# A change to a kernel

A Trainium2 kernel in Tile. Each change is traced through the code before it is run; then its result is given, and at the end why.

## The inputs

From the reference program:

~~~python
kernel_name = 'mk_macaron_d1_jaxref_r4_a65c74'
~~~

The reference program's inputs, by name, type and shape:

~~~text
L0_attn_x: float32 [8, 1024, 256]
L0_attn_gamma_h: float32 [256]
L0_attn_wq_h: float32 [256, 512]
L0_attn_wkv_h: float32 [256, 1024]
L0_attn_wo_h: float32 [512, 256]
L0_attn_ln_g: float32 [256]
L0_attn_ln_b: float32 [256]
L0_attn_wqkv_l: float32 [256, 1536]
L0_attn_wo_l: float32 [512, 256]
L0_attn_rt_q: float32 [256]
L0_attn_rt_kv: float32 [256]
L0_ffn_router_w: float32 [256, 8]
L0_ffn_router_b: float32 [8]
L0_ffn_W1: float32 [8, 256, 128]
L0_ffn_b1: float32 [8, 128]
L0_ffn_W2: float32 [8, 128, 256]
L0_ffn_b2: float32 [8, 256]
~~~

## The kernel

This version passes the check below. Lines that stand in the diff are not repeated here, as marked.

~~~python
# ... lines 1 to 3 stand in the diff
from concourse import mybir
from concourse.bass import ts
from concourse.masks import make_identity
# ... lines 7 to 16 stand in the diff
KD = D // P
E, FE = 8, 128
H, DH, W = 8, 64, 64
INNER = H * DH
KI = INNER // P
NSEL = 256
HALF = 512
NPAD = N + 2 * W
# ... lines 25 to 30 stand in the diff
    tc: tile.TileContext,
    x: bass.AP,
    gamma_h: bass.AP,
    wq_h: bass.AP,
    wkv_h: bass.AP,
    wo_h: bass.AP,
    ln_g: bass.AP,
    ln_b: bass.AP,
    wqkv_l: bass.AP,
    wo_l: bass.AP,
    rt: bass.AP,
    router_w: bass.AP,
    router_b: bass.AP,
    w1: bass.AP,
    b1: bass.AP,
    w2: bass.AP,
    b2: bass.AP,
    out: bass.AP,
# ... lines 49 to 100 stand in the diff
    nc.gpsimd.affine_select(
        out=later,
        in_=later,
        compare_op=ALU.is_gt,
        fill=0.0,
        base=0,
# ... lines 107 to 133 stand in the diff
    def evict(dst, src):
        flip[0] ^= 1
        if flip[0]:
            nc.vector.tensor_copy(dst, src)
        else:
# ... lines 139 to 144 stand in the diff
        ve = two.tile([P, NT], F32, tag="ve", name=f"ve_{n}")
        rstd = two.tile([P, NT], F32, tag="rstd", name=f"rstd_{n}")
        for t in range(NT):
            nc.vector.bn_stats(st[:, t, :], src[:, t, :])
            nc.vector.bn_aggr(mv[:, t, :], st[:, t, :])
        nc.vector.tensor_scalar_add(ve, mv[:, :, 1], EPS)
        nc.gpsimd.tensor_tensor(rstd, ve, mhalf, op=ALU.pow)
        return mv, rstd
    def normalise(dst, src, mv, rstd, t):
# ... lines 154 to 287 stand in the diff
            for j in range(2):
                if mask is not None:
                    nc.tensor.matmul(
                        sim[:, j, :, :], half, mask, start=True, stop=False
                    )
                r = slice(j * DH, (j + 1) * DH)
                for c in range(2):
                    nc.tensor.matmul(
                        sim[:, j, c, :],
                        qT[r, 2 * g + c, q0 : q0 + P],
                        kT[r, 2 * g + c, k0 : k0 + 2 * P],
                        start=(mask is None),
                        stop=(mask is None or c == 1),
                    )
            nmax = three.tile([P, 4], F32, tag="nmax", name=f"nmax_{n}_{g}")
            nc.vector.tensor_reduce(
                nmax.rearrange("p (c j) -> p c j", c=2),
                sim.rearrange("p j c k -> p c j k"),
                axis=AX.X,
                op=ALU.max,
                negate=True,
            )
            a = two.tile([P, 4, 2 * P], F32, tag="a", name=f"a_{n}_{g}")
            asum = three.tile([P, 4], F32, tag="asum", name=f"asum_{n}_{g}")
# ... lines 312 to 318 stand in the diff
                        bias=nmax[:, i : i + 1],
                        accum_out=asum[:, i : i + 1],
                    )
            nc.vector.reciprocal(asum, asum)
            aT = []
            for kc in range(2):
                pa = bank(f"pa_{n}_{g}_{kc}")
                for i in range(4):
                    nc.tensor.transpose(pa[:, ts(i, P)], a[:, i, ts(kc, P)], ident)
                at = two.tile([P, 4, P], F32, tag=f"at{kc}", name=f"at_{n}_{g}_{kc}")
                evict(at.rearrange("p i q -> p (i q)"), pa)
                aT.append(at)
            for i in range(4):
                hh = slice((4 * g + i) * DH, (4 * g + i + 1) * DH)
                for kc in range(2):
                    nc.tensor.matmul(
                        pav[:, hh],
                        aT[kc][:, i, :],
                        v(kc)[:, hh],
                        start=(kc == 0),
                        stop=(kc == 1),
                    )
            quad = slice(4 * g * DH, 4 * (g + 1) * DH)
            nc.vector.tensor_tensor(
                lo[:, quad].rearrange("p (i d) -> p i d", d=DH),
                pav[:, quad].rearrange("p (i d) -> p i d", d=DH),
                asum.unsqueeze(2).to_broadcast([P, 4, DH]),
                op=ALU.mult,
            )
# ... lines 348 to 361 stand in the diff
                    1.0,
                    rt_sb[:, r, :],
                    op0=ALU.mult,
                    op1=ALU.mult,
                    accum_out=sc[:, r, t : t + 1],
                )
        n2 = two.tile([P, NT], F32, tag="n2", name=f"n2_{n}")
        nc.vector.tensor_tensor(n2, mv[:, :, 0], mv[:, :, 0], op=ALU.mult)
        nc.vector.tensor_tensor(n2, n2, mv[:, :, 1], op=ALU.add)
        nc.vector.tensor_scalar(n2, n2, float(D), 1e-24, op0=ALU.mult, op1=ALU.max)
        rn = two.tile([P, NT], F32, tag="rn", name=f"rn_{n}")
        nc.gpsimd.tensor_tensor(rn, n2, mhalf, op=ALU.pow)
        for t in range(NT):
            nc.vector.tensor_scalar_mul(x1[:, t, :], x1[:, t, :], rn[:, t : t + 1])
        rbuf = big.tile([P, BIG], F32, tag="big", name=f"rbuf_{n}")
        for r in range(2):
            for hf in range(2):
                pr = bank(f"pr_{n}_{r}_{hf}")
                for i in range(4):
                    t = 4 * hf + i
                    nc.tensor.matmul(
                        pr[:, ts(i, P)],
                        sc[:, r, t : t + 1].to_broadcast([P, P]),
                        ident,
                        start=True,
                        stop=True,
                    )
                evict(rbuf[:, r * N + hf * HALF : r * N + (hf + 1) * HALF], pr)
        above = two.tile([P, 2, NT], F32, tag="above", name=f"above_{n}")
        tied = two.tile([P, 2, NT], F32, tag="tied", name=f"tied_{n}")
        for r in (1, 0):
            row = rbuf[:, r * N : (r + 1) * N]
            for t in range(NT):
                s = sc[:, r, t : t + 1]
                j1 = two.tile([P, N], BF16, tag="cmp", name=f"cmp1_{n}_{r}_{t}")
                nc.vector.tensor_scalar(
                    j1,
                    row,
                    s,
                    0.0,
                    op0=ALU.is_gt,
                    op1=ALU.add,
                    accum_out=above[:, r, t : t + 1],
                )
                j2 = two.tile([P, N], BF16, tag="cmp", name=f"cmp2_{n}_{r}_{t}")
                nc.vector.scalar_tensor_tensor(
                    j2[:, t * P :],
                    row[:, t * P :],
                    s,
                    later[:, : N - t * P],
                    op0=ALU.is_equal,
                    op1=ALU.mult,
                    accum_out=tied[:, r, t : t + 1],
                )
        rank = two.tile([P, 2, NT], F32, tag="rank", name=f"rank_{n}")
        nc.vector.tensor_tensor(rank, above, tied, op=ALU.add)
        hbuf = big.tile([P, BIG], F32, tag="big", name=f"hbuf_{n}")
        zT = hbuf[:, :1024].rearrange("p (r k c) -> p r k c", r=2, k=KD)
        hqT = hbuf[:, 1024:2048].rearrange("p (c q) -> p c q", c=KI)
        hkT = hbuf[:, 2048:3072].rearrange("p (c q) -> p c q", c=KI)
        hv = hbuf[:, 3072:4096].rearrange("p (c i) -> p c i", c=2)
        hot = {}
        for r in (1, 0):
            hot[r] = rbuf[:, r * 2048 : (r + 1) * 2048].rearrange("p (t j) -> p t j", t=NT)
            for t in range(NT):
                nc.vector.tensor_scalar(
                    hot[r][:, t, :], iota_s, rank[:, r, t : t + 1], None, op0=ALU.is_equal
                )
            for k in range(KD):
                pz = bank(f"pz_{n}_{r}_{k}")
                for t in range(NT):
                    nc.tensor.matmul(
                        pz[:, :NSEL],
                        x1[:, t, ts(k, P)],
                        hot[r][:, t, :],
                        start=(t == 0),
                        stop=(t == NT - 1),
                    )
                nc.vector.tensor_scalar_mul(
                    zT[:, r, k, :], pz[:, :NSEL], gam16[:, k : k + 1]
                )
        hotT = one.tile([P, 2, N], F32, tag="hotT", name=f"hotT_{n}")
        for jc in range(2):
            for hf in range(2):
                pp = bank(f"pp_{n}_{jc}_{hf}")
                for i in range(4):
                    nc.tensor.transpose(
                        pp[:, ts(i, P)], hot[0][:, 4 * hf + i, ts(jc, P)], ident
                    )
                evict(hotT[:, jc, ts(hf, HALF)], pp)
        for c in range(KI):
            pq = bank(f"pq_{n}_{c}")
            for k in range(KD):
                nc.tensor.matmul(
                    pq[:, :NSEL],
                    wq_sb[:, k, ts(c, P)],
                    zT[:, 0, k, :],
                    start=(k == 0),
                    stop=(k == KD - 1),
                )
            nc.scalar.mul(hqT[:, c, :], pq[:, :NSEL], DH**-0.5)
            pk = bank(f"pk_{n}_{c}")
            for k in range(KD):
                nc.tensor.matmul(
                    pk[:, :NSEL],
                    wkv_sb[:, k, ts(c, P)],
                    zT[:, 1, k, :],
                    start=(k == 0),
                    stop=(k == KD - 1),
                )
            nc.vector.tensor_copy(hkT[:, c, :], pk[:, :NSEL])
        for jc in range(2):
            pv = bank(f"pv_{n}_{jc}")
            for k in range(KD):
                nc.tensor.matmul(
                    pv,
                    zT[:, 1, k, ts(jc, P)],
                    wkv_sb[:, k, INNER:],
                    start=(k == 0),
                    stop=(k == KD - 1),
                )
            evict(hv[:, jc, :], pv)
        ho = one.tile([P, 2, D], F32, tag="ho", name=f"ho_{n}")
        for qt in range(2):
            loT = attend(
                hqT, qt * P, hkT, 0, lambda kc: hv[:, kc, :], None, f"{n}h{qt}"
            )
            pho = bank(f"pho_{n}_{qt}")
            for c in range(KI):
                nc.tensor.matmul(
                    pho[:, :D],
                    loT[:, c, :],
                    woh_sb[:, c, :],
                    start=(c == 0),
                    stop=(c == KI - 1),
# ... lines 497 to 509 stand in the diff
        ho, hotT = heavy(x1, mv, n)
        v = big.tile([P, BIG], F32, tag="big", name=f"v_{n}")
        v = v.rearrange("p (s i) -> p s i", i=INNER)
        kT = big.tile([P, BIG], F32, tag="big", name=f"kT_{n}")
        kT = kT.rearrange("p (c m) -> p c m", c=KI)
        qT = big.tile([P, BIG], F32, tag="big", name=f"qT_{n}")
        qT = qT[:, : KI * N].rearrange("p (c m) -> p c m", c=KI)
        for s in range(NT + 1):
            pv = bank(f"lv_{n}_{s}")
            for k in range(KD):
                nc.tensor.matmul(
                    pv,
                    xT[:, k, ts(s, P)],
                    wqkv_sb[:, k, 2 * INNER :],
                    start=(k == 0),
                    stop=(k == KD - 1),
                )
            evict(v[:, s, :], pv)
        KC = NPAD // 3
        for c in range(KI):
            for m in range(3):
                pk = bank(f"lk_{n}_{c}_{m}")
                for k in range(KD):
                    nc.tensor.matmul(
                        pk[:, :KC],
                        wqkv_sb[:, k, INNER + c * P : INNER + (c + 1) * P],
                        xT[:, k, ts(m, KC)],
                        start=(k == 0),
                        stop=(k == KD - 1),
                    )
                evict(kT[:, c, ts(m, KC)], pk[:, :KC])
            for hf in range(2):
                pq = bank(f"lq_{n}_{c}_{hf}")
                for k in range(KD):
                    nc.tensor.matmul(
                        pq,
                        wqkv_sb[:, k, ts(c, P)],
                        xT[:, k, W + hf * HALF : W + (hf + 1) * HALF],
                        start=(k == 0),
# ... lines 549 to 554 stand in the diff
                qT,
                t * P,
# ... lines 557 to 563 stand in the diff
            for c in range(KI):
                nc.tensor.matmul(
                    po[:, :D], loT[:, c, :], wol_sb[:, c, :], start=(c == 0), stop=False
                )
            for jc in range(2):
                nc.tensor.matmul(
                    po[:, :D],
                    hotT[:, jc, ts(t, P)],
                    ho[:, jc, :],
# ... lines 573 to 589 stand in the diff
    from concourse.bass_utils import run_bass_kernel_spmd
    def rows(a):
        a = np.asarray(a)
        return a.reshape(-1, P, a.shape[-1]).transpose(1, 0, 2)
    def column(a):
        return np.asarray(a).reshape(-1, P).T
    at = {k[len("L0_attn_") :]: v for k, v in inputs.items() if k.startswith("L0_attn_")}
    ff = {k[len("L0_ffn_") :]: v for k, v in inputs.items() if k.startswith("L0_ffn_")}
    given = {
        "x": at["x"],
        "gamma_h": column(at["gamma_h"]),
        "wq_h": rows(at["wq_h"]),
        "wkv_h": rows(at["wkv_h"]),
        "wo_h": rows(at["wo_h"]),
        "ln_g": column(at["ln_g"]),
        "ln_b": column(at["ln_b"]),
        "wqkv_l": rows(at["wqkv_l"]),
        "wo_l": rows(at["wo_l"]),
        "rt": np.stack([np.asarray(at["rt_q"]), np.asarray(at["rt_kv"])]),
        "router_w": rows(ff["router_w"]),
        "router_b": ff["router_b"],
        "w1": np.asarray(ff["W1"]).reshape(E, KD, P, FE).transpose(2, 1, 0, 3),
        "b1": np.asarray(ff["b1"]).T,
        "w2": np.asarray(ff["W2"]).transpose(1, 0, 2),
        "b2": ff["b2"],
    }
    nc = bacc.Bacc("TRN2", target_bir_lowering=False, num_devices=1)
    arrays, args = {}, []
    for name, a in given.items():
        a = np.ascontiguousarray(a)
        arrays[f"in_{name}"] = a
        args.append(
            nc.dram_tensor(f"in_{name}", a.shape, mybir.dt.from_np(a.dtype), kind="ExternalInput").ap()
        )
    args.append(nc.dram_tensor("out_x", (B, N, D), F32, kind="ExternalOutput").ap())
    with tile.TileContext(nc) as tc:
        macaron(tc, *args)
    r = run_bass_kernel_spmd(nc, [arrays], core_ids=[0])
    return r.results[0]["out_x"]
~~~

## The check

Each version is built for the chip and then run in the instruction-level simulator with its race detector on. The run must end, and the outputs must be finite and agree with the reference within bounds. A version can fail by a data race, a semaphore race, a deadlock, NaN or inf, wrong values, a read of memory that it has not written, or a refusal by the build. The simulator fills memory that was never written with NaN and refuses most reads of bytes that still belong to an earlier tile. Tile gives a tile its slot at its first write; tiles of one tag take their slots in the order in which the code first writes them, while other ready work may be reordered; a deadlock over slots is found when the kernel is built.

## Change 1, to the kernel above

~~~diff
--- before.py
+++ after.py
@@ -1,3 +1,4 @@
+import math
 from contextlib import ExitStack
 import concourse.bass as bass
 import concourse.tile as tile
@@ -7,10 +8,15 @@
 from concourse._compat import with_exitstack
 F32 = mybir.dt.float32
 BF16 = mybir.dt.bfloat16
+I32 = mybir.dt.int32
 AF = mybir.ActivationFunctionType
 ALU = mybir.AluOpType
 AX = mybir.AxisListType
 PSUM = bass.MemoryType.PSUM
+DRAM = bass.MemoryType.DRAM
+SP = mybir.EngineType.SP
+SYNC = mybir.DependencyInfo(mybir.DependencyClass.Sync, mybir.DependencyReason.DATA)
+ISSUE = mybir.DependencyInfo(mybir.DependencyClass.NoSync, mybir.DependencyReason.DATA)
 P = 128
 B, N, D = 8, 1024, 256
 NT = N // P
@@ -25,6 +31,10 @@
 BIG = 4608
 EPS = 1e-5
 MASKED = -(2.0**100)
+G = 2
+GT = G * NT
+NS = 40
+WROW = KD * FE + D + 1
 @with_exitstack
 def macaron(
     ctx: ExitStack,
@@ -49,52 +59,57 @@
 ):
     nc = tc.nc
     cons = ctx.enter_context(tc.tile_pool(name="cons", bufs=1))
-    hpool = ctx.enter_context(tc.tile_pool(name="h", bufs=2))
+    rows = ctx.enter_context(tc.tile_pool(name="rows", bufs=2))
     big = ctx.enter_context(tc.tile_pool(name="big", bufs=3))
     one = ctx.enter_context(tc.tile_pool(name="one", bufs=1))
     two = ctx.enter_context(tc.tile_pool(name="two", bufs=2))
     three = ctx.enter_context(tc.tile_pool(name="three", bufs=3))
     psim = ctx.enter_context(tc.tile_pool(name="psim", bufs=2, space=PSUM))
     pmm = ctx.enter_context(tc.tile_pool(name="pmm", bufs=4, space=PSUM))
-    def load_h(b):
-        h = hpool.tile([P, NT, D], F32, tag="h", name=f"h{b}")
-        src = x[b].rearrange("(t p) d -> p t d", p=P)
-        for i in range(2):
-            nc.sync.dma_start(out=h[:, ts(i, NT // 2), :], in_=src[:, ts(i, NT // 2), :])
-        return h
-    h_next = load_h(0)
+    dram = ctx.enter_context(tc.tile_pool(name="dram", bufs=1, space=DRAM))
+    slots = ctx.enter_context(tc.tile_pool(name="slots", bufs=3, space=DRAM))
+    h_a = dram.tile([B, N, D], F32, tag="h_a", name="h_a")
+    h_b = dram.tile([B, N, D], F32, tag="h_b", name="h_b")
+    wpk = dram.tile([E, P, WROW], F32, tag="wpk", name="wpk")
+    by_slot = [dram.tile([NS * P, D], F32, tag=f"xs{i}", name=f"xs{i}") for i in range(2)]
+    def by_tile(src, b):
+        return src[b].rearrange("(t p) d -> p t d", p=P)
     def load(src, name):
         t = cons.tile(list(src.shape), F32, tag=name, name=name)
         nc.scalar.dma_start(out=t, in_=src)
         return t
     rw_sb = load(router_w, "rw_sb")
-    b1_sb = load(b1, "b1_sb")
-    b2_sb = load(b2, "b2_sb")
     rb_sb = cons.tile([P, E], F32, tag="rb_sb", name="rb_sb")
     nc.scalar.dma_start(out=rb_sb, in_=router_b.partition_broadcast(P))
-    w1_sb = load(w1, "w1_sb")
-    w2_sb = load(w2, "w2_sb")
-    rt_sb = cons.tile([P, 2, D], F32, tag="rt_sb", name="rt_sb")
-    nc.scalar.dma_start(out=rt_sb, in_=rt.partition_broadcast(P))
-    lng_sb = load(ln_g, "lng_sb")
-    lnb_sb = load(ln_b, "lnb_sb")
-    gam_sb = load(gamma_h, "gam_sb")
-    wq_sb = load(wq_h, "wq_sb")
-    wkv_sb = load(wkv_h, "wkv_sb")
-    woh_sb = load(wo_h, "woh_sb")
-    wqkv_sb = load(wqkv_l, "wqkv_sb")
-    wol_sb = load(wo_l, "wol_sb")
+    wpk_p = wpk.rearrange("e p c -> p e c")
+    for k in range(KD):
+        nc.scalar.dma_start(out=wpk_p[:, :, ts(k, FE)], in_=w1[:, k, :, :])
+    nc.scalar.dma_start(out=wpk_p[:, :, KD * FE : KD * FE + D], in_=w2)
+    with nc.allow_non_contiguous_dma(reason="one bias for each expert and feature"):
+        nc.scalar.dma_start(out=wpk_p[:, :, WROW - 1], in_=b1)
+    zero = cons.tile([P, D], F32, tag="zero", name="zero")
+    nc.vector.memset(zero, 0.0)
+    for xs in by_slot:
+        nc.sync.dma_start(
+            out=xs.rearrange("(i p) d -> p i d", p=P),
+            in_=zero.unsqueeze(1).to_broadcast([P, NS, D]),
+        )
     ident = cons.tile([P, P], F32, tag="ident", name="ident")
     make_identity(nc, ident)
     mhalf = cons.tile([P, NT], F32, tag="mhalf", name="mhalf")
     nc.gpsimd.memset(mhalf, -0.5)
-    iota_s = cons.tile([P, NSEL], F32, tag="iota_s", name="iota_s")
-    nc.gpsimd.iota(
-        iota_s,
-        pattern=[[1, NSEL]],
+    econst = cons.tile([P, GT], F32, tag="econst", name="econst")
+    nc.gpsimd.memset(econst, math.e)
+    lower = cons.tile([P, E, E], F32, tag="lower", name="lower")
+    nc.gpsimd.memset(lower, 1.0)
+    nc.gpsimd.affine_select(
+        out=lower,
+        in_=lower,
+        compare_op=ALU.is_gt,
+        fill=0.0,
         base=0,
+        pattern=[[1, E], [-1, E]],
         channel_multiplier=0,
-        allow_small_or_imprecise_dtypes=True,
     )
     later = cons.tile([P, N], BF16, tag="later", name="later")
     nc.gpsimd.memset(later, 1.0)
@@ -107,27 +122,66 @@
         pattern=[[1, N]],
         channel_multiplier=-1,
     )
-    lower = cons.tile([P, E, E], F32, tag="lower", name="lower")
-    nc.gpsimd.memset(lower, 1.0)
-    nc.gpsimd.affine_select(
-        out=lower,
-        in_=lower,
-        compare_op=ALU.is_gt,
-        fill=0.0,
+    ones = cons.tile([P, P], F32, tag="ones", name="ones")
+    nc.gpsimd.memset(ones, 1.0)
+    ones_b = cons.tile([P, P], BF16, tag="ones_b", name="ones_b")
+    nc.gpsimd.memset(ones_b, 1.0)
+    first = cons.tile([P, NS], F32, tag="first", name="first")
+    nc.gpsimd.iota(
+        first,
+        pattern=[[P, NS]],
         base=0,
-        pattern=[[1, E], [-1, E]],
         channel_multiplier=0,
+        allow_small_or_imprecise_dtypes=True,
+    )
+    b2_sb = cons.tile([96, D], F32, tag="b2_sb", name="b2_sb")
+    nc.vector.memset(b2_sb, 0.0)
+    expert = cons.tile([96, 1], F32, tag="expert", name="expert")
+    nc.gpsimd.memset(expert, -1.0)
+    for i in range(3):
+        nc.scalar.dma_start(out=b2_sb[32 * i : 32 * i + E, :], in_=b2)
+        nc.gpsimd.iota(
+            expert[32 * i : 32 * i + 32, :],
+            pattern=[[0, 1]],
+            base=0,
+            channel_multiplier=1,
+            allow_small_or_imprecise_dtypes=True,
+        )
+    b2_part = cons.tile([96, D], BF16, tag="b2_part", name="b2_part")
+    b2_s = cons.tile([96, D], BF16, tag="b2_s", name="b2_s")
+    nc.vector.tensor_copy(b2_s, b2_sb)
+    for i in range(1, 3):
+        nc.vector.tensor_copy(b2_part, b2_sb)
+        nc.vector.tensor_tensor(b2_sb, b2_sb, b2_part, op=ALU.subtract)
+        nc.vector.tensor_copy(b2_s[32 * i : 32 * i + 32, :], b2_sb[32 * i : 32 * i + 32, :])
+    rt_sb = cons.tile([P, 2, D], F32, tag="rt_sb", name="rt_sb")
+    nc.scalar.dma_start(out=rt_sb, in_=rt.partition_broadcast(P))
+    lng_sb = load(ln_g, "lng_sb")
+    lnb_sb = load(ln_b, "lnb_sb")
+    gam_sb = load(gamma_h, "gam_sb")
+    wq_sb = load(wq_h, "wq_sb")
+    wkv_sb = load(wkv_h, "wkv_sb")
+    woh_sb = load(wo_h, "woh_sb")
+    wqkv_sb = load(wqkv_l, "wqkv_sb")
+    wol_sb = load(wo_l, "wol_sb")
+    iota_s = cons.tile([P, NSEL], F32, tag="iota_s", name="iota_s")
+    nc.gpsimd.iota(
+        iota_s,
+        pattern=[[1, NSEL]],
+        base=0,
+        channel_multiplier=0,
+        allow_small_or_imprecise_dtypes=True,
     )
     half = cons.tile([P, P], BF16, tag="half", name="half")
     nc.gpsimd.memset(half, 0.0)
     nc.gpsimd.memset(half[0:1, 0:W], 1.0)
     nc.gpsimd.memset(half[32:33, W : 2 * W], 1.0)
-    wmask = cons.tile([P, 3, 2, 4 * W], BF16, tag="wmask", name="wmask")
+    wmask = cons.tile([P, 3, 4 * W], BF16, tag="wmask", name="wmask")
     nc.gpsimd.memset(wmask, 0.0)
-    nc.gpsimd.memset(wmask[0:1, :, :, 3 * W :], MASKED)
-    nc.gpsimd.memset(wmask[0:1, 0, :, 0:W], MASKED)
-    nc.gpsimd.memset(wmask[32:33, :, :, 0:W], MASKED)
-    nc.gpsimd.memset(wmask[32:33, 2, :, 3 * W :], MASKED)
+    nc.gpsimd.memset(wmask[0:1, :, 3 * W :], MASKED)
+    nc.gpsimd.memset(wmask[0:1, 0, 0:W], MASKED)
+    nc.gpsimd.memset(wmask[32:33, :, 0:W], MASKED)
+    nc.gpsimd.memset(wmask[32:33, 2, 3 * W :], MASKED)
     gam16 = cons.tile([P, KD], F32, tag="gam16", name="gam16")
     nc.vector.tensor_scalar_mul(gam16, gam_sb, D**0.5)
     flip = [0]
@@ -139,6 +193,13 @@
             nc.scalar.copy(dst, src)
     def bank(name):
         return pmm.tile([P, HALF], F32, tag="mm", name=name)
+    last_of = {AF.Exp: None, AF.Gelu: None}
+    def activate(dst, src, func, **kw):
+        i = nc.scalar.activation(dst, src, func, **kw).ins
+        before = last_of[AF.Gelu if func == AF.Exp else AF.Exp]
+        if before is not None:
+            tc.add_manual_dep(i, before.name, ISSUE, reason="tables take turns")
+        last_of[func] = i
     def stats(src, n):
         st = two.tile([P, NT, 6], F32, tag="st", name=f"st_{n}")
         mv = two.tile([P, NT, 2], F32, tag="mv", name=f"mv_{n}")
@@ -154,134 +215,248 @@
         nc.vector.tensor_scalar(
             dst, src, mv[:, t, 0:1], rstd[:, t : t + 1], op0=ALU.subtract, op1=ALU.mult
         )
-    def normalised_T(src, mv, rstd, n, affine):
+    def logits(y, lg, s, n):
+        mv, rstd = stats(y, n)
+        pl = bank(f"pl_{n}")
+        for hf in range(2):
+            pt = [bank(f"pt_{n}_{hf}_{k}") for k in range(KD)]
+            for i in range(4):
+                t = 4 * hf + i
+                normalise(y[:, t, :], y[:, t, :], mv, rstd, t)
+                for k in range(KD):
+                    nc.tensor.transpose(pt[k][:, ts(i, P)], y[:, t, ts(k, P)], ident)
+            yT = one.tile([P, KD, HALF], F32, tag="yTf", name=f"yTf_{n}_{hf}")
+            for k in range(KD):
+                evict(yT[:, k, :], pt[k])
+            for i in range(4):
+                t = 4 * hf + i
+                for k in range(KD):
+                    nc.tensor.matmul(
+                        pl[:, ts(t, E)],
+                        yT[:, k, ts(i, P)],
+                        rw_sb[:, k, :],
+                        start=(k == 0),
+                        stop=(k == KD - 1),
+                    )
+        nc.vector.tensor_tensor(
+            lg[:, ts(s, NT), :],
+            pl[:, : NT * E].rearrange("p (t e) -> p t e", e=E),
+            rb_sb.unsqueeze(1).to_broadcast([P, NT, E]),
+            op=ALU.add,
+        )
+    def plan(lg, n):
+        rank = one.tile([P, GT, E], F32, tag="erank", name=f"erank_{n}")
+        for s in range(G):
+            ls = lg[:, ts(s, NT), :]
+            mine = ls.unsqueeze(3).to_broadcast([P, NT, E, E])
+            other = ls.unsqueeze(2).to_broadcast([P, NT, E, E])
+            gt = two.tile([P, NT, E, E], F32, tag="cmp", name=f"gt_{n}_{s}")
+            eq = two.tile([P, NT, E, E], F32, tag="cmp", name=f"eq_{n}_{s}")
+            nc.vector.tensor_tensor(gt, other, mine, op=ALU.is_gt)
+            nc.vector.tensor_tensor(eq, other, mine, op=ALU.is_equal)
+            nc.vector.tensor_tensor(
+                eq, eq, lower.unsqueeze(1).to_broadcast([P, NT, E, E]), op=ALU.mult
+            )
+            nc.vector.tensor_tensor(gt, gt, eq, op=ALU.add)
+            nc.vector.tensor_reduce(rank[:, ts(s, NT), :], gt, axis=AX.X, op=ALU.add)
+        chosen = one.tile([P, GT, E], BF16, tag="chosen", name=f"chosen_{n}")
+        nc.vector.tensor_scalar(chosen, rank, 2.0, None, op0=ALU.is_lt)
+        pc = bank(f"pc_{n}")
+        nc.tensor.matmul(
+            pc[:, :P], later[:, :P], chosen.rearrange("p t e -> p (t e)"), start=True, stop=True
+        )
+        nc.tensor.matmul(
+            pc[:, P : 2 * P], ones_b, chosen.rearrange("p t e -> p (t e)"), start=True, stop=True
+        )
+        cnt = one.tile([P, E, GT], F32, tag="cnt", name=f"cnt_{n}")
+        nc.vector.tensor_copy(cnt, pc[:, P : 2 * P].rearrange("p (t e) -> p e t", e=E))
+        upto = one.tile([P, E, GT], F32, tag="upto", name=f"upto_{n}")
+        nc.vector.tensor_tensor_scan(
+            upto.rearrange("p e t -> p (e t)"),
+            ones,
+            cnt.rearrange("p e t -> p (e t)"),
+            0.0,
+            op0=ALU.mult,
+            op1=ALU.add,
+        )
+        tot = one.tile([P, E], F32, tag="tot", name=f"tot_{n}")
+        nc.vector.tensor_reduce(tot, cnt, axis=AX.X, op=ALU.add)
+        pad_i = one.tile([P, E], I32, tag="pad_i", name=f"pad_i_{n}")
+        nc.vector.tensor_scalar_add(pad_i, tot, float(P - 1))
+        nc.vector.tensor_single_scalar(pad_i, pad_i, -P, op=ALU.bitwise_and)
+        pad = one.tile([P, E], F32, tag="pad", name=f"pad_{n}")
+        nc.vector.tensor_copy(pad, pad_i)
+        end = one.tile([P, E], F32, tag="end", name=f"end_{n}")
+        nc.vector.tensor_tensor_scan(end, ones[:, :E], pad, 0.0, op0=ALU.mult, op1=ALU.add)
+        off = one.tile([P, E], F32, tag="off", name=f"off_{n}")
+        nc.vector.tensor_tensor(off, end, pad, op=ALU.subtract)
+        nc.vector.tensor_tensor(off, off, tot, op=ALU.add)
+        nc.vector.tensor_tensor(off, off, upto[:, :, GT - 1], op=ALU.subtract)
+        nc.vector.tensor_tensor(upto, upto, cnt, op=ALU.subtract)
+        nc.vector.tensor_tensor(
+            upto, upto, off.unsqueeze(2).to_broadcast([P, E, GT]), op=ALU.add
+        )
+        slot = one.tile([P, GT, E], F32, tag="slot", name=f"slot_{n}")
+        nc.vector.tensor_tensor(
+            slot,
+            pc[:, :P].rearrange("p (t e) -> p t e", e=E),
+            upto.rearrange("p e t -> p t e"),
+            op=ALU.add,
+        )
+        at, best = [], None
+        for c in range(2):
+            mine = one.tile([P, GT, E], F32, tag="mine", name=f"mine_{n}_{c}")
+            nc.vector.tensor_scalar(mine, rank, float(c), None, op0=ALU.is_equal)
+            took = one.tile([P, GT, E], F32, tag="took", name=f"took_{n}_{c}")
+            nc.vector.tensor_tensor(took, mine, slot, op=ALU.mult)
+            at_f = one.tile([P, GT], F32, tag="at_f", name=f"at_f_{n}_{c}")
+            nc.vector.tensor_reduce(at_f, took, axis=AX.X, op=ALU.add)
+            at_i = three.tile([P, GT], I32, tag=f"at{c}_i", name=f"at{c}_i_{n}")
+            nc.vector.tensor_copy(at_i, at_f)
+            at.append(at_i)
+            nc.vector.tensor_tensor(took, mine, lg, op=ALU.mult)
+            l = one.tile([P, GT], F32, tag=f"best{c}", name=f"best{c}_{n}")
+            nc.vector.tensor_reduce(l, took, axis=AX.X, op=ALU.add)
+            best = l if c == 0 else (best, l)
+        e = one.tile([P, GT], F32, tag="gexp", name=f"gexp_{n}")
+        nc.vector.tensor_tensor(e, best[1], best[0], op=ALU.subtract)
+        ex = one.tile([P, GT], F32, tag="gex", name=f"gex_{n}")
+        nc.gpsimd.tensor_tensor(ex, econst, e, op=ALU.pow)
+        gate = [
+            three.tile([P, GT], F32, tag=f"gate{c}", name=f"gate{c}_{n}") for c in range(2)
+        ]
+        nc.vector.tensor_scalar(e, ex, 1.0, 2.0, op0=ALU.add, op1=ALU.mult)
+        nc.vector.reciprocal(gate[0], e)
+        nc.vector.tensor_tensor(gate[1], gate[0], ex, op=ALU.mult)
+        cmp = two.tile([P, NS, E], F32, tag="cmp", name=f"ends_{n}")
+        nc.vector.tensor_tensor(
+            cmp,
+            end.unsqueeze(1).to_broadcast([P, NS, E]),
+            first.unsqueeze(2).to_broadcast([P, NS, E]),
+            op=ALU.is_le,
+        )
+        te = one.tile([P, NS], F32, tag="te", name=f"te_{n}")
+        nc.vector.tensor_reduce(te, cmp, axis=AX.X, op=ALU.add)
+        nc.vector.tensor_scalar_min(te, te, float(E - 1))
+        te_i = two.tile([1, NS], I32, tag="te_i", name=f"te_i_{n}")
+        nc.vector.tensor_copy(te_i, te[0:1, :])
+        sel = two.tile([96, NS], BF16, tag="sel", name=f"sel_{n}")
+        nc.vector.tensor_scalar(sel, te[:96, :], expert, None, op0=ALU.is_equal)
+        return at, gate, te_i, sel
+    def route(ys, lg, xs, n):
+        at, gate, te_i, sel = plan(lg, n)
+        sent = []
+        for t in range(GT):
+            for c in range(2):
+                i = nc.gpsimd.indirect_dma_start(
+                    xs,
+                    bass.IndirectOffsetOnAxis(ap=at[c][:, t : t + 1], axis=0),
+                    ys[t // NT][:, t % NT, :],
+                    None,
+                    bounds_check=NS * P - 1,
+                ).ins
+                if sent:
+                    tc.declare_no_dep(i, group=f"sent_{n}", reason="no two tokens share a slot")
+                    tc.add_manual_dep(i, sent[0].name, ISSUE, reason="which waits for readers")
+                tc.add_to_no_dep_group(f"sent_{n}", i)
+                sent.append(i)
+        return at, gate, te_i, sel, xs, sent
+    def experts(routed, n):
+        _, _, te_i, sel, xs, sent = routed
+        ys = slots.tile([NS * P, D], F32, tag="ys", name=f"ys_{n}")
+        for j in range(NS // 2):
+            m = f"{n}_{j}"
+            xp = three.tile([P, 2, D], F32, tag="xp", name=f"xp_{m}")
+            rows = slice(2 * j * P, 2 * (j + 1) * P)
+            i = nc.sync.dma_start(out=xp, in_=xs[rows, :].rearrange("(i p) d -> p i d", p=P)).ins
+            for s in sent:
+                tc.add_manual_dep(i, s.name, SYNC, reason="all rows are in their slots")
+            wt = two.tile([P, 2, WROW], F32, tag="wt", name=f"wt_{m}")
+            for i in range(2):
+                v = nc.values_load(
+                    te_i[0:1, 2 * j + i : 2 * j + i + 1], engines=[SP], min_val=0, max_val=E - 1
+                )
+                nc.sync.dma_start(
+                    out=wt[:, i, :],
+                    in_=wpk[bass.ds(v, 1), :, :].rearrange("e p c -> (e p) c"),
+                )
+            pt = bank(f"pt_{m}")
+            for i in range(2):
+                for k in range(KD):
+                    nc.tensor.transpose(pt[:, ts(2 * i + k, P)], xp[:, i, ts(k, P)], ident)
+            xT = two.tile([P, 2, KD, P], F32, tag="xT", name=f"xT_{m}")
+            evict(xT.rearrange("p i k c -> p (i k c)"), pt)
+            ph = bank(f"ph_{m}")
+            act = two.tile([P, 2, P], F32, tag="act", name=f"act_{m}")
+            for i in range(2):
+                for k in range(KD):
+                    nc.tensor.matmul(
+                        ph[:, ts(i, P)],
+                        wt[:, i, ts(k, FE)],
+                        xT[:, i, k, :],
+                        start=(k == 0),
+                        stop=(k == KD - 1),
+                    )
+                activate(
+                    act[:, i, :], ph[:, ts(i, P)], AF.Gelu, bias=wt[:, i, WROW - 1 : WROW]
+                )
+            po = bank(f"po_{m}")
+            for i in range(2):
+                nc.tensor.matmul(
+                    po[:, ts(i, D)],
+                    sel[:, 2 * j + i : 2 * j + i + 1].to_broadcast([96, P]),
+                    b2_s,
+                    start=True,
+                    stop=False,
+                )
+                nc.tensor.matmul(
+                    po[:, ts(i, D)],
+                    act[:, i, :],
+                    wt[:, i, KD * FE : KD * FE + D],
+                    start=False,
+                    stop=True,
+                )
+            yp = two.tile([P, 2, D], F32, tag="yp", name=f"yp_{m}")
+            evict(yp.rearrange("p i d -> p (i d)"), po)
+            nc.sync.dma_start(out=ys[rows, :].rearrange("(i p) d -> p i d", p=P), in_=yp)
+        return ys
+    def combine(dst, routed, ys, s, t, n):
+        at, gate = routed[:2]
+        for c in range(2):
+            col = slice(s * NT + t, s * NT + t + 1)
+            got = two.tile([P, D], F32, tag=f"got{c}", name=f"got{c}_{n}_{t}")
+            nc.gpsimd.indirect_dma_start(
+                got,
+                None,
+                ys,
+                bass.IndirectOffsetOnAxis(ap=at[c][:, col], axis=0),
+                bounds_check=NS * P - 1,
+            )
+            nc.vector.scalar_tensor_tensor(
+                dst, got, gate[c][:, col], dst, op0=ALU.mult, op1=ALU.add
+            )
+    def normalised_T(src, mv, rstd, n):
         yT = one.tile([P, KD, NPAD], F32, tag="yT", name=f"yT_{n}")
         for hf in range(2):
             pt = [bank(f"pt_{n}_{hf}_{k}") for k in range(KD)]
             for i in range(4):
                 t = 4 * hf + i
-                y = three.tile([P, D], F32, tag="y", name=f"y_{n}_{t}")
+                y = two.tile([P, D], F32, tag="junk", name=f"y_{n}_{t}")
                 normalise(y, src[:, t, :], mv, rstd, t)
                 for k in range(KD):
                     nc.tensor.transpose(pt[k][:, ts(i, P)], y[:, ts(k, P)], ident)
             for k in range(KD):
-                dst = yT[:, k, W + hf * HALF : W + (hf + 1) * HALF]
-                if affine:
-                    nc.vector.tensor_scalar(
-                        dst,
-                        pt[k],
-                        lng_sb[:, k : k + 1],
-                        lnb_sb[:, k : k + 1],
-                        op0=ALU.mult,
-                        op1=ALU.add,
-                    )
-                else:
-                    evict(dst, pt[k])
+                nc.vector.tensor_scalar(
+                    yT[:, k, W + hf * HALF : W + (hf + 1) * HALF],
+                    pt[k],
+                    lng_sb[:, k : k + 1],
+                    lnb_sb[:, k : k + 1],
+                    op0=ALU.mult,
+                    op1=ALU.add,
+                )
         return yT
-    def gates(yT, n):
-        pl = bank(f"pl_{n}")
-        for t in range(NT):
-            for k in range(KD):
-                nc.tensor.matmul(
-                    pl[:, ts(t, E)],
-                    yT[:, k, W + t * P : W + (t + 1) * P],
-                    rw_sb[:, k, :],
-                    start=(k == 0),
-                    stop=(k == KD - 1),
-                )
-        lg = one.tile([P, NT, E], F32, tag="lg", name=f"lg_{n}")
-        nc.vector.tensor_tensor(
-            lg,
-            pl[:, : NT * E].rearrange("p (t e) -> p t e", e=E),
-            rb_sb.unsqueeze(1).to_broadcast([P, NT, E]),
-            op=ALU.add,
-        )
-        mine = lg.unsqueeze(3).to_broadcast([P, NT, E, E])
-        other = lg.unsqueeze(2).to_broadcast([P, NT, E, E])
-        gt = two.tile([P, NT, E, E], F32, tag="cmp", name=f"gt_{n}")
-        eq = two.tile([P, NT, E, E], F32, tag="cmp", name=f"eq_{n}")
-        nc.vector.tensor_tensor(gt, other, mine, op=ALU.is_gt)
-        nc.vector.tensor_tensor(eq, other, mine, op=ALU.is_equal)
-        nc.vector.tensor_tensor(
-            eq, eq, lower.unsqueeze(1).to_broadcast([P, NT, E, E]), op=ALU.mult
-        )
-        nc.vector.tensor_tensor(gt, gt, eq, op=ALU.add)
-        rank = one.tile([P, NT, E], F32, tag="erank", name=f"erank_{n}")
-        nc.vector.tensor_reduce(rank, gt, axis=AX.X, op=ALU.add)
-        top = one.tile([P, NT], F32, tag="top", name=f"top_{n}")
-        nc.vector.tensor_reduce(top, lg, axis=AX.X, op=ALU.max)
-        ex = one.tile([P, NT, E], F32, tag="ex", name=f"ex_{n}")
-        nc.vector.tensor_tensor(
-            ex, lg, top.unsqueeze(2).to_broadcast([P, NT, E]), op=ALU.subtract
-        )
-        nc.scalar.activation(ex, ex, AF.Exp)
-        nc.vector.scalar_tensor_tensor(
-            ex, rank, 2.0, ex, op0=ALU.is_lt, op1=ALU.mult
-        )
-        tot = one.tile([P, NT], F32, tag="tot", name=f"tot_{n}")
-        nc.vector.tensor_reduce(tot, ex, axis=AX.X, op=ALU.add)
-        nc.vector.reciprocal(tot, tot)
-        g = one.tile([P, NT, E], F32, tag="g", name=f"g_{n}")
-        nc.vector.tensor_tensor(
-            g, ex, tot.unsqueeze(2).to_broadcast([P, NT, E]), op=ALU.mult
-        )
-        return g
-    def ffn(h, n):
-        mv, rstd = stats(h, n)
-        yT = normalised_T(h, mv, rstd, n, False)
-        g = gates(yT, n)
-        gTs, rows = [], []
-        for hf in range(2):
-            pg = bank(f"pg_{n}_{hf}")
-            for i in range(4):
-                nc.tensor.matmul(
-                    pg[:E, ts(i, P)], g[:, 4 * hf + i, :], ident, start=True, stop=True
-                )
-            gT = two.tile([E, HALF], F32, tag="gT", name=f"gT_{n}_{hf}")
-            evict(gT, pg[:E, :])
-            row = two.tile([P, 2, HALF], F32, tag="row", name=f"row_{n}_{hf}")
-            for e in range(E):
-                c = 32 * (e % 4)
-                nc.sync.dma_start(out=row[c : c + 1, e // 4, :], in_=gT[e : e + 1, :])
-            gTs.append(gT)
-            rows.append(row)
-        for hf in range(2):
-            act = big.tile([P, BIG], F32, tag="big", name=f"act_{n}_{hf}")
-            act = act[:, : E * HALF].rearrange("p (e c) -> p e c", e=E)
-            for e in range(E):
-                gb = three.tile([P, HALF], F32, tag="gb", name=f"gb_{n}_{hf}_{e}")
-                c = 32 * (e % 4)
-                nc.gpsimd.partition_broadcast(gb, rows[hf][c : c + 1, e // 4, :])
-                ph = bank(f"ph_{n}_{hf}_{e}")
-                for k in range(KD):
-                    nc.tensor.matmul(
-                        ph,
-                        w1_sb[:, k, e, :],
-                        yT[:, k, W + hf * HALF : W + (hf + 1) * HALF],
-                        start=(k == 0),
-                        stop=(k == KD - 1),
-                    )
-                nc.scalar.activation(act[:, e, :], ph, AF.Gelu, bias=b1_sb[:, e : e + 1])
-                nc.vector.tensor_tensor(act[:, e, :], act[:, e, :], gb, op=ALU.mult)
-            for i in range(4):
-                t = 4 * hf + i
-                po = bank(f"po_{n}_{t}")
-                nc.tensor.matmul(
-                    po[:, :D], gTs[hf][:, ts(i, P)], b2_sb, start=True, stop=False
-                )
-                for e in range(E):
-                    nc.tensor.matmul(
-                        po[:, :D],
-                        act[:, e, ts(i, P)],
-                        w2_sb[:, e, :],
-                        start=False,
-                        stop=(e == E - 1),
-                    )
-                nc.vector.scalar_tensor_tensor(
-                    h[:, t, :], po[:, :D], 0.5, h[:, t, :], op0=ALU.mult, op1=ALU.add
-                )
     def attend(qT, q0, kT, k0, v, mask, n):
-        lo = two.tile([P, INNER], F32, tag="lo", name=f"lo_{n}")
+        lo = one.tile([P, INNER], F32, tag="lo", name=f"lo_{n}")
         pav = bank(f"pav_{n}")
         for g in range(2):
             sim = psim.tile([P, 2, 2, 2 * P], F32, tag="sim", name=f"sim_{n}_{g}")
@@ -312,7 +487,7 @@
             for c in range(2):
                 for j in range(2):
                     i = 2 * c + j
-                    nc.scalar.activation(
+                    activate(
                         a[:, i, :],
                         sim[:, j, c, :],
                         AF.Exp,
@@ -348,14 +523,14 @@
         plt = bank(f"plt_{n}")
         for c in range(KI):
             nc.tensor.transpose(plt[:, ts(c, P)], lo[:, ts(c, P)], ident)
-        loT = two.tile([P, KI, P], F32, tag="loT", name=f"loT_{n}")
+        loT = one.tile([P, KI, P], F32, tag="loT", name=f"loT_{n}")
         evict(loT.rearrange("p c q -> p (c q)"), plt)
         return loT
     def heavy(x1, mv, n):
         sc = two.tile([P, 2, NT], F32, tag="sc", name=f"sc_{n}")
         for t in range(NT):
             for r in range(2):
-                junk = three.tile([P, D], F32, tag="y", name=f"junk_{n}_{t}_{r}")
+                junk = two.tile([P, D], F32, tag="junk", name=f"junk_{n}_{t}_{r}")
                 nc.vector.scalar_tensor_tensor(
                     junk,
                     x1[:, t, :],
@@ -497,13 +672,18 @@
                 )
             evict(ho[:, qt, :], pho[:, :D])
         return ho, hotT
-    def attention(h, n):
-        mv, rstd = stats(h, f"{n}a")
+    def attention(routed, ys, s, b):
+        n = f"{b}at"
         x1 = one.tile([P, NT, D], F32, tag="x1", name=f"x1_{n}")
+        nc.sync.dma_start(out=x1, in_=by_tile(x, b))
         for t in range(NT):
-            normalise(x1[:, t, :], h[:, t, :], mv, rstd, t)
+            combine(x1[:, t, :], routed, ys, s, t, n)
+        nc.sync.dma_start(out=by_tile(h_a, b), in_=x1)
+        mv, rstd = stats(x1, f"{n}a")
+        for t in range(NT):
+            normalise(x1[:, t, :], x1[:, t, :], mv, rstd, t)
         mv, rstd = stats(x1, f"{n}b")
-        xT = normalised_T(x1, mv, rstd, f"{n}b", True)
+        xT = normalised_T(x1, mv, rstd, f"{n}b")
         for k in range(KD):
             nc.gpsimd.memset(xT[:, k, :W], 0.0)
             nc.gpsimd.memset(xT[:, k, W + N :], 0.0)
@@ -549,6 +729,7 @@
                         stop=(k == KD - 1),
                     )
                 nc.scalar.mul(qT[:, c, ts(hf, HALF)], pq, DH**-0.5)
+        y = rows.tile([P, NT, D], F32, tag="rows", name=f"rows_{n}")
         for t in range(NT):
             kind = 0 if t == 0 else 2 if t == NT - 1 else 1
             loT = attend(
@@ -557,7 +738,7 @@
                 kT,
                 t * P,
                 lambda kc: v[:, t + kc, :],
-                wmask[:, kind, :, :],
+                wmask[:, kind].unsqueeze(1).to_broadcast([P, 2, 4 * W]),
                 f"{n}l{t}",
             )
             po = bank(f"lo_{n}_{t}")
@@ -573,17 +754,51 @@
                     start=False,
                     stop=(jc == 1),
                 )
-            nc.vector.tensor_tensor(h[:, t, :], po[:, :D], h[:, t, :], op=ALU.add)
-    for b in range(B):
-        h = h_next
-        if b + 1 < B:
-            h_next = load_h(b + 1)
-        ffn(h, f"{b}f0")
-        attention(h, f"{b}at")
-        ffn(h, f"{b}f1")
-        dst = out[b].rearrange("(t p) d -> p t d", p=P)
-        for i in range(2):
-            nc.sync.dma_start(out=dst[:, ts(i, NT // 2), :], in_=h[:, ts(i, NT // 2), :])
+            ha = two.tile([P, D], F32, tag="ha", name=f"ha_{n}_{t}")
+            nc.sync.dma_start(out=ha, in_=by_tile(h_a, b)[:, t, :])
+            nc.vector.tensor_tensor(y[:, t, :], po[:, :D], ha, op=ALU.add)
+        nc.sync.dma_start(out=by_tile(h_b, b), in_=y)
+        return y
+    def first_rows(b):
+        y = rows.tile([P, NT, D], F32, tag="rows", name=f"rows_{b}")
+        nc.sync.dma_start(out=y, in_=by_tile(x, b))
+        return y
+    def last(routed, ys, s, b):
+        for t in range(NT):
+            o = two.tile([P, D], F32, tag="ha", name=f"o_{b}_{t}")
+            nc.sync.dma_start(out=o, in_=by_tile(h_b, b)[:, t, :])
+            combine(o, routed, ys, s, t, f"{b}o")
+            nc.sync.dma_start(out=by_tile(out, b)[:, t, :], in_=o)
+    first_routed, first_out, last_routed = {}, {}, {}
+    def R0(g):
+        lg = one.tile([P, GT, E], F32, tag="lg", name=f"lg_{g}a")
+        ys = [first_rows(g * G + s) for s in range(G)]
+        for s in range(G):
+            logits(ys[s], lg, s, f"{g * G + s}f0")
+        first_routed[g] = route(ys, lg, by_slot[0], f"{g}f0")
+    def E0(g):
+        first_out[g] = experts(first_routed[g], f"{g}f0")
+    def A(g):
+        lg = one.tile([P, GT, E], F32, tag="lg", name=f"lg_{g}b")
+        ys = []
+        for s in range(G):
+            ys.append(attention(first_routed[g], first_out[g], s, g * G + s))
+            logits(ys[s], lg, s, f"{g * G + s}f1")
+        last_routed[g] = route(ys, lg, by_slot[1], f"{g}f1")
+    def E1(g):
+        ys = experts(last_routed[g], f"{g}f1")
+        for s in range(G):
+            last(last_routed[g], ys, s, g * G + s)
+    NG = B // G
+    R0(0)
+    E0(0)
+    for g in range(NG):
+        if g + 1 < NG:
+            R0(g + 1)
+        A(g)
+        if g + 1 < NG:
+            E0(g + 1)
+        E1(g)
 def kernel(**inputs):
     import numpy as np
     import concourse.bacc as bacc
~~~

### Trace

1. The diff in order.
   - Constants: `G=2`, `GT=16`, `NS=40`, `WROW=513`.
   - Pools: `h` gives way to `rows` (2 bufs) plus two DRAM pools holding `h_a`, `h_b`, `wpk`, `xs0`, `xs1` and `ys` (3 bufs).
   - Setup: weights packed into `wpk`, both `xs` zeroed, new constants (`econst`, `ones`, `ones_b`, `first`, `expert`, `b2_s`), and `wmask` loses a dimension.
   - `activate` adds NoSync edges between Exp and Gelu.
   - `logits`, `plan`, `route`, `experts`, `combine` replace `gates` and `ffn`.
   - `lo` and `loT` go to one buffer; `y`/`junk` go to two.
   - `attention` loads `x1`, spills to `h_a`, returns `y`, writes `h_b`; the driver interleaves groups R0, E0, A, E1.

2. Packing. `w1[:, k, :, :]` is [128,8,128] and so is `wpk_p[:, :, ts(k, FE)]`. `w2` is [128,8,256] into columns 256..511, and `b1` [128,8] goes into column 512. All 513 columns have a writer, and the bias read `WROW - 1 : WROW` is column 512.

3. Does b2 survive the split? Rows 0..31 of `b2_s` take bf16(b2). At i=1, `b2_sb` becomes the residual and rows 32..63 take it; at i=2 rows 64..95 take the second residual. `expert` holds 0..31 in each 32-row block, so `sel` picks rows e, 32+e and 64+e. The three parts carry about 24 bits. Partition starts are 0, 32 and 64. The memset covers rows no DMA writes, so the 96-row contraction reads no unwritten bytes.

4. Slot arithmetic. `later[p,m]` is 1 for m>p, so `pc[:, :P]` counts earlier partitions; `ones_b` gives tile totals. Both products sit in one bank with start=True on disjoint columns; the second clears bits only, and the Trainium skill's PSUM page says data stays. The scan length is 8*16 = 128, matching `ones`. `off` = end - pad + tot - upto[last], the padded start less the sum of earlier experts' totals. Adding the exclusive running count leaves padded start plus count within the expert. Counts stay below 2^24.

5. Capacity. Two groups members give 2048 tokens, 4096 choices. The padded total is at most 4096 + 8*127 = 5112, and as a multiple of 128 at most 4992, below 5120 = NS*P: the last row of `xs` is 5119, equal to `bounds_check`. `te` counts ends at or below `first`; trailing unused blocks are clamped to 7, so `wpk` is never indexed past 7.

6. `pad_i`: adding 127 and converting to int32 is exact, and AND with -128 rounds down to a block. The skill's VectorE operand page says raw-bit mode is exact on the lane with a raw immediate; how the builder encodes -128 is not printed.

7. Gates. `pow(e, best1 - best0)` has a base of 2.718 and an exponent at most 0, so it lies in [0,1]. `gate0` = 1/(2(1+ex)), `gate1` = gate0*ex. The old 0.5 factor and top-2 normalisation are both kept. GpSimd touches SBUF only here.

8. Scatter ordering. There are 32 indirect DMAs per route. Could `sent[1]` overwrite rows that the previous group's `experts` still reads? `sent[0]` writes `xs` and waits for those readers and the zero fill; later ones carry a NoSync edge to `sent[0]` on the same gpsimd queue. Waits are taken by the issuing sequencer before dispatch, so later scatters cannot issue before the readers finish. They are unordered among themselves, but step 4 gives each (token, choice) its own slot. Closed.

9. Does each `xp` read see every scatter? It gets a Sync edge to all 32. Completion is therefore awaited individually, not inferred from the last. Rows no token takes hold zero or old finite activations, and no `at` index names them.

10. `combine` gathers from `ys` after 20 stores of 256 rows, covering 5120 rows. The gather depends on those stores through the DRAM tile. `x1` is loaded, accumulated, stored to `h_a`, then normalised in place: the store precedes the overwrite by a tracked WAR. `y` to `h_b`, then `logits`, has the same form. The scattered rows are normalised ones, as the old FFN consumed.

11. Slots over the group loop. `at`/`gate` (3): writes come R0(0), R0(1), A(0), R0(2), A(1), R0(3), A(2), A(3). R0(2) can reuse R0(0), last read in A(0); A(1) can reuse R0(1), last read by its own attention earlier; R0(3) can reuse A(0), read in E1(0). `te_i`/`sel` (2): A(0) reuses R0(0), read in E0(0); R0(2) reuses R0(1), read in E0(1). `rows` (2): both released by the scatters. Every releasing read is traced before the new write, so no cycle appears.

12. Activation edges: each Gelu points to the last Exp already traced and vice versa. Edges go backwards in program order only, so no cycle forms with step 11.

13. PSUM. `psim` is 2*2 banks and `pmm` 4, giving 8. In `logits` the order of first writes is pt0, pt1, pl, pt0', pt1'; the fifth takes pt0's slot after its evict. In `experts`, `po` column ranges run one complete group after another in the bank.

14. SBUF bytes per partition, padded to 32.
    - `cons`: small tiles and `later` 4960; b2 family 2080; `rt_sb` and columns 2144; weights 32768; `iota_s`, `half`, `wmask`, `gam16` 2848. Total 44800.
    - `rows` 16384; `big` 55296.
    - `one`: yTf 4096, plan tiles 3968, yT 9216, lo+loT 4096, hotT 8192, ho 2048, x1 8192, lg 512. Total 40320.
    - `two`: 24480 each, including `wt` 4128, `a` 4096, at0+at1 4096, cmp 2048. Total 48960.
    - `three`: 2368 each. Total 7104.
    The sum is 212864 against 208 KiB = 212992. It fits with 128 bytes left; the skill gives the limit only as approximately 208 KiB.

15. Shapes elsewhere. `wmask[:, kind]` [128,256] broadcast to [128,2,256] matches `sim[:, j, :, :]`, and a zero step is a free-dimension step, legal for a moving operand. The `sel` broadcast stationary has zero column step, within the range stated for fast weight load. Rebinding `i` inside `experts` happens after its last use under the old meaning, and `rows` there is a local name of `experts` that leaves the pool `rows` alone.

16. `values_load` on SP reads `te_i[0:1, ...]`, written whole by VectorE; the DMA using the register issues from the same SP queue. Register pressure of 40 loads per call cannot be totalled from the printed lines.

17. Weighing. Arithmetic, slot lifetimes and bank use close. The riskiest new access is the unordered scatter into `xs`, closed by the NoSync edge to `sent[0]` plus the Sync edges on the `xp` load. What remains is the 128-byte space margin and the builder's view of indirect DMA on DRAM tiles. The forecast is a pass, with a build refusal the likeliest alternative.

Verdict before the run: it passes the check (chance of passing: 72 in 100).

### Result

The version was refused by the build.

~~~text
ValueError: Not enough space for pool "three" with 6.9375 kb per partition, max_allocated=0 in MemoryType.SB. There was 6.90625 kb per partition left
  Pool allocated at kernel.py:66
  line 841, in kernel: macaron(tc, *args)
~~~

## Trying a fix

The message says pool "three" needs 6.9375 kb per partition, 7104 bytes, while 6.90625 kb, 7072 bytes, is left: 32 bytes short. Step 14 gets the same 7104, and 205760 bytes for `cons`, `rows`, `big`, `one` and `two`. So only 212832 bytes were available, 160 below the 212992 that step 14 took as the limit; what holds the 160 is not printed. The change's new constants and working tiles set off the overrun. A repair has to free at least 32 bytes while keeping every live value. `zero`, 1024 bytes in `cons`, is the cheapest: only the two fills of `by_slot` read it, yet `cons` keeps it for the whole kernel. The tag `ha` in `two` already has slots of exactly [P, D] F32, first needed in `attention`.

~~~diff
--- before.py
+++ after.py
@@ -88,5 +88,5 @@
     with nc.allow_non_contiguous_dma(reason="one bias for each expert and feature"):
         nc.scalar.dma_start(out=wpk_p[:, :, WROW - 1], in_=b1)
-    zero = cons.tile([P, D], F32, tag="zero", name="zero")
+    zero = two.tile([P, D], F32, tag="ha", name="zero")
     nc.vector.memset(zero, 0.0)
     for xs in by_slot:
~~~

`cons` falls by 1024 bytes and `two` does not grow, so 8096 bytes remain for the 7104 of `three`. The second `ha` tile written after `zero` reuses its slot and waits for the two fills, which depend only on the memset, so no cycle arises. The build stopped at allocation, so the scatters, manual edges, register loads and values of the change are still unproved; they are the main risk. Chance of passing: 79 in 100.

The patched version passed the check.

The run confirms that freeing 1024 bytes lets every pool fit, and that the scatters, manual edges and values behind the refusal pass; the patched version was not run on a chip. The patch cures the fault: `zero` gives up only its permanent place. In exchange the second `ha` write after it waits for both fills. `three` now has 992 bytes to spare. The tag `junk` in `two` would serve equally.

## Why change 1 failed

The sum over all SBUF pools that are open together, here all of them, of bytes per buffer times `bufs` must fit in what the builder leaves free in each partition, and the message gives what is left of that for the pool it names. The rule comes from the message. A constant with a tag of its own in a `bufs=1` pool that stays open, as `cons` does, counts for the whole kernel, however briefly it is read. Before the change the kernel passed, so its smaller set of pools fitted.

On a chip. The build refuses this version, so no program exists and nothing reaches a chip.

The trace in hindsight. Step 14 went wrong at its last line: "It fits with 128 bytes left; the skill gives the limit only as approximately 208 KiB." Its pool sums are right. What was assumed is that 208 KiB is an exact budget, available in full to the pools. The Trainium skill's SBUF page only calls it an approximate usable size, so a margin of 128 bytes was not evidence of a fit.

The printed code showed the sum pressed against that figure before the run, and showed `zero` as a permanent tile used only in setup. It did not show what takes the missing bytes. Step 17 did name the space margin and a build refusal as the main alternative, but ranked a pass above it.

Step 11 leaves out that `rows` slots written by `attention` are also read by the store to `h_b`; `logits` then normalises `y` in place behind that store, so the scatters still come last. That changes no result, as the patched version's pass bears out.

To carry over. When a change adds pools and constants until the padded SBUF sum lies within a few hundred bytes of 208 KiB, treat that limit as approximate and the fit as unproven. Look for setup-only tiles held in a `bufs=1` constant pool.
